# A change to a kernel

A Trainium2 kernel in raw Bass. Each change is traced through the code before it is run; then its result is given, and at the end why.

## The inputs

From the reference program:

~~~python
kernel_name = 'mk_gnn_resnorm_d4_gnn_r32_5e09a2'
~~~

The reference program's inputs, by name, type and shape:

~~~text
x: float32 [3125, 128]
src: int32 [50000]
dst: int32 [50000]
edge_attr_128: float32 [50000, 128]
L0_gnn_u: float32 [1, 64]
L0_gnn_W1a: float32 [256, 256]
L0_gnn_b1a: float32 [256]
L0_gnn_W1b: float32 [256, 256]
L0_gnn_b1b: float32 [256]
L0_gnn_W2a: float32 [384, 256]
L0_gnn_b2a: float32 [256]
L0_gnn_W2b: float32 [256, 128]
L0_gnn_b2b: float32 [128]
L1_gnn_W1: float32 [128, 128]
L1_gnn_att_src1: float32 [4, 32]
L1_gnn_att_dst1: float32 [4, 32]
L1_gnn_b1: float32 [128]
L1_gnn_W2: float32 [128, 128]
L1_gnn_att_src2: float32 [1, 128]
L1_gnn_att_dst2: float32 [1, 128]
L1_gnn_b2: float32 [128]
L2_gnn_Ws0: float32 [128, 256]
L2_gnn_Wn0: float32 [128, 256]
L2_gnn_b0: float32 [256]
L2_gnn_Ws1: float32 [256, 256]
L2_gnn_Wn1: float32 [256, 256]
L2_gnn_b1: float32 [256]
L2_gnn_Ws2: float32 [256, 128]
L2_gnn_Wn2: float32 [256, 128]
L2_gnn_b2: float32 [128]
L3_gnn_mlp_w: float32 [128, 128]
L3_gnn_mlp_b: float32 [128]
L3_gnn_scale: float32 [128]
~~~

## The kernel

This version passes the check below. Parts that the changes do not touch are left out, as marked.

~~~python
from contextlib import ExitStack
import concourse.bass as bass
from concourse import mybir
F32 = mybir.dt.float32
BF16 = mybir.dt.bfloat16
I32 = mybir.dt.int32
ALU = mybir.AluOpType
ACT = mybir.ActivationFunctionType
AX_X = mybir.AxisListType.X
P = 128
N_NODES, N_EDGES, D = 3125, 50000, 128
NB = -(-N_EDGES // P)
NT = 26
NODES = NT * P
S = NB + NT - 1
# ... lines 16 to 18 left out
CH = 98
NCH = 4
BCH = S // 4
COLS = 416
NCOL = NODES // COLS
PAD_NODE = NODES - 1
RING_GROUPS = {"mlp": 12, "sage0": 13, "sage1": 13, "sage2": 13}
RING_FIRST = {"mlp": 9, "sage0": 0, "sage1": 0, "sage2": 0}
# ... lines 27 to 29 left out
EPS = 1e-5
HEADS = 4
assert NG % UNROLL == 0 and UNROLL % 2 == 0 and S % (2 * G) == 0 and NCH * CH >= NB and NCOL * COLS == NODES and S <= 512 and NT * P > N_NODES + 1
assert all(n > LAG + 1 and NB + RING_FIRST[k] <= 16 * n * G for k, n in RING_GROUPS.items())
WEIGHTS = {"W1a": (2, 256), "W1bT": (2, 256), "W2a": (3, 256), "W2b": (2, 128), "gW1": (1, 128), "gW2": (1, 128),
# ... lines 35 to 42 stand in the diff
        out[name] = at
# ... lines 44 to 50 stand in the diff
SUMS = {"mlp": 2 * P + 1, "gat1": D + 2 * HEADS, "gat2": D + 2, "sage0": P, "sage1": 2 * P, "sage2": P, "pool": 2 * D}
# ... lines 52 to 60 stand in the diff
NPACK = -(-NT // 4)
TERMS = (384, 448)
def fills_read(upto, who):
    return sum(f[2] == who for f in FILLS[:upto])
def packs(per):
    return [list(range(a, min(a + per, NT))) for a in range(0, NT, per)]
SAGE = ["sage0", "sage1", "sage2"]
SQUARED = ["mlp", "gat1", "gat2", "sage0", "sage1", "sage2", "pool"]
SUMMED_ON_DVE = ["mlp", "gat1", "gat2", "sage1", "pool"]
def ring_counts():
    out, had = {}, [0] * max(RING_GROUPS.values())
    for k, n in RING_GROUPS.items():
        for j in range(NBG):
            had[j % n] += 16 * min(G, NB - j * G)
# ... lines 75 to 81 stand in the diff
        def sem(name):
            return ctx.enter_context(nc.semaphore(name))
        table = {k: nc.dram_tensor(f"table_{k}", (NODES, ROW[k]), F32, kind="Internal").ap() for k in PASSES}
        neg_rows = nc.dram_tensor("neg_rows", (S, P), BF16, kind="Internal").ap()
        rel_rows = nc.dram_tensor("rel_rows", (S, P), BF16, kind="Internal").ap()
        ps = ctx.enter_context(nc.psum_tensor("ps", [P, 8, 512], F32))
        big = sb("big", [P, 6, NODES])
        x_sb = sb("x_sb", [P, NT, D])
        xT = sb("xT", [P, NODES])
# ... lines 91 to 97 stand in the diff
        iota_i = sb("iota_i", [P, S], I32)
        iota = sb("iota", [P, S])
        part_i = sb("part_i", [P, 1], I32)
        part = sb("part", [P, 1])
        src_idx = sb("src_idx", [P, S], I32)
        dst_rel = sb("dst_rel", [P, S])
        last_rel = sb("last_rel", [P, S])
        tile_i = sb("tile_i", [1, S], I32)
        block_i = sb("block_i", [1, S], I32)
        slot_i = {"mlp": sb("slot_mlp", [1, S], I32), "sage": sb("slot_sage", [1, S], I32)}
        neg_one = sb("neg_one", [P, 1])
        src_block = sb("src_block", [P, NB], I32)
        zeros = sb("zeros", [1, 512])
        adst = sb("adst", [P, NT, 3 * HEADS], BF16)
        Wc = sb("Wc", [P, 2, 256])
        bc = sb("bc", [1, 256])
        gcat = {"gat1": sb("gcat1", [P, D + 2 * HEADS]), "gat2": sb("gcat2", [P, D + 2])}
        att_block = sb("att_block", [P, 2 * HEADS])
        head_mask = sb("head_mask", [P, HEADS])
        small = sb("small", [P, 8, NT * HEADS])
        stat = sb("stat", [P, 3, NT])
        inv_row = sb("inv_row", [P, NT])
# ... lines 120 to 157 left out
        sum_T = big[:, 0:3, :]
        def sum_rows(k):
            at = lo if k == "sage2" else 0
            return part_of_big(at, NT * SUMS[k]).rearrange("p (t f) -> p t f", t=NT)
        spare = big[:, 2, :]
        node_sums = ps[:, 0:7, :].rearrange("p a n -> p (a n)")[:, 0:NODES].rearrange("p (t f) -> p t f", t=NT)
        slot_f = {"mlp": ea_sb[0:1, 0, :, :].rearrange("p g e -> p (g e)")[:, 0:S], "sage": s_run[0:1, 0, 0:S]}
        over = {"mlp": ea_sb[0:1, 1, :, :].rearrange("p g e -> p (g e)")[:, 0:S], "sage": s_run[0:1, 1, 0:S]}
        big_rows = big[:, 3:5, :].rearrange("p a n -> p (a n)").rearrange("p (t f) -> p t f", t=NT)
        y_flat = y_sb[:, :, :].rearrange("p t f -> p (t f)")
        turned = y_flat[:, 0:2048].rearrange("p (b g f) -> p b g f", b=2, g=G)
        hp = y_flat[:, 2048:3072].rearrange("p (b n) -> p b n", b=2)
        hidden = h_sb[:, :, :].rearrange("p t f -> p (t f)")[:, 0:8 * COLS].rearrange("p (k u n) -> p k u n", k=2, u=4)
        flags = y_sb[0:1, :, :].rearrange("p t f -> p (t f)")
        def neg_node(m):
            return hidden[:, 0, m, :]
        def pos_node(m):
            return hidden[:, 1, m, :]
        def weight(name, c, m0=0, m=None):
# ... lines 177 to 185 stand in the diff
            return row.unsqueeze(1).to_broadcast([P, NT, D])
        def pick(t):
            return slice(t * P, (t + 1) * P)
        def pack_columns(u):
            tiles = packs(4)[u]
            return slice(tiles[0] * D, (tiles[-1] + 1) * D)
        edges_loaded, weights_loaded, x_loaded = sem("edges_loaded"), sem("weights_loaded"), sem("x_loaded")
# ... lines 193 to 203 left out
        fill_done, read_by = sem("fill_done"), {"act": sem("read_by_act"), "dve": sem("read_by_dve")}
# ... lines 205 to 215 left out
        y_half, y_made, row_summed = sem("y_half"), sem("y_made"), sem("row_summed")
        squares_summed = sem("squares_summed")
        sums_scaled = sem("sums_scaled")
        edges_weighed, loops_weighed, loops_added, attended = (
            sem("edges_weighed"), sem("loops_weighed"), sem("loops_added"), sem("attended"))
        totals_bounded, totals_inverted = sem("totals_bounded"), sem("totals_inverted")
        negative_ready, positive_ready = sem("negative_ready"), sem("positive_ready")
        agg_scaled = sem("agg_scaled")
        slots_ready, sums_read = sem("slots_ready"), sem("sums_read")
        ring_filled = [sem(f"ring_filled{q}") for q in range(max(RING_GROUPS.values()))]
# ... lines 226 to 231 stand in the diff
        edge_product, pre_ready, parts_ready, elu_ready = (
            sem("edge_product"), sem("pre_ready"), sem("parts_ready"), sem("elu_ready"))
        neg_loaded = [sem("neg_loaded0"), sem("neg_loaded1")]
        rel_loaded = [sem("rel_loaded0"), sem("rel_loaded1")]
        squares_ready, term_done, heads_turned = sem("squares_ready"), sem("term_done"), sem("heads_turned")
# ... lines 237 to 283 left out
        def _(sp):
            sp.dma_start(edges_in[0:CH, :], edges_i).then_inc(edges_loaded, 16)
            sp.dma_start(xT[:, :], xT_in).then_inc(x_loaded, 16)
            def write_parts(to, rows_sb, per, ready):
                units = packs(per)
                for i in range(TABLE_PARTS):
# ... lines 290 to 292 left out
                    sp.dma_start(to[:, tiles, :], rows_sb[:, tiles, :]).then_inc(table_written, 16)
# ... lines 294 to 345 left out
            for u, tiles in enumerate(packs(4)):
                sp.wait_ge(x_ready, 3 * NPACK + u + 1)
# ... lines 348 to 353 left out
        def _(pool):
# ... lines 355 to 357 left out
            def gather_pass(k, *freed):
                to, loaded = [rows[:, 0], rows[:, 1]], gathered
# ... lines 360 to 391 left out
        def _(pe):
# ... lines 393 to 400 left out
            def fill(name, u):
                n = FIRST_FILL[name] + u
                if n >= RING:
                    who = FILLS[n - RING][2]
                    pe.wait_ge(read_by[who], fills_read(n - RING + 1, who))
                return ps[:, n % RING, :]
            def row_products(name, per, width, terms, bias, wait_for=None):
                for u, tiles in enumerate(packs(per)):
                    bank = fill(name, u)
                    if wait_for:
                        wait_for(tiles)
                    for i, t in enumerate(tiles):
                        to = bank[:, i * width:(i + 1) * width]
                        for n, (act, w) in enumerate(terms):
                            mm = pe.matmul(to, act[:, pick(t)], w, start=(n == 0),
                                           stop=(n == len(terms) - 1 and bias is None))
                        if bias is not None:
                            mm = pe.matmul(to, ones[0:1, :], bias, start=False, stop=True)
                    mm.then_inc(fill_done, 1)
            def column_products(name, terms_of):
                for c in range(NCOL):
                    at = slice(c * COLS, (c + 1) * COLS)
                    for m in range(2):
                        bank = fill(name, 2 * c + m)
                        terms = terms_of(m)
                        for n, (w, act) in enumerate(terms):
                            mm = pe.matmul(bank[:, 0:COLS], w, act[:, at], start=(n == 0), stop=(n == len(terms) - 1))
                        mm.then_inc(fill_done, 1)
            def turn_rows(name, of, ready, before=0):
                for u, tiles in enumerate(packs(4)):
                    bank = fill(name, u)
                    pe.wait_ge(ready, before + u + 1)
# ... lines 433 to 439 stand in the diff
            pe.wait_ge(read_by["dve"], fills_read(FIRST_FILL["Wc"], "dve"))
            for n, k in enumerate((0, 1, 3)):
                for c in range(NCH):
                    mm = pe.matmul(ps[:, 2 + n, 0:S], edges_f[0:CH, k, c, :], sel[0:CH, c, :],
                                   start=(c == 0), stop=(c == NCH - 1))
                mm.then_inc(cols_moved, 1)
            for q in range(4):
                at = slice(q * BCH, (q + 1) * BCH)
                for n, k in enumerate((1, 2)):
                    for c in range(NCH):
                        pe.matmul(ps[0:BCH, 5 + q % 2, n * P:(n + 1) * P], sel[0:CH, c, at], edges_f[0:CH, k, c, :],
                                  start=(c == 0), stop=(c == NCH - 1))
                mm = pe.matmul(ps[0:BCH, 5 + q % 2, 2 * P:2 * P + 1], moved[0:NT - 1, at], ones[0:NT - 1, 0:1],
# ... lines 453 to 457 left out
            for m in range(2):
                bank = fill("Wc", m)
# ... lines 460 to 463 left out
            bank = fill("Wc", 2)
            for k in range(2):
                pe.matmul(bank[0:1, 0:256], weight("b1b", 0, k, 1), weight("W2a", 1 + k), start=(k == 0), stop=False)
            pe.wait_ge(read_by["dve"], fills_read(FIRST_FILL["Wc"] + 2, "dve"))
# ... lines 468 to 491 left out
            pe.wait_ge(read_by["dve"], fills_read(FIRST_FILL["mT"], "dve"))
# ... lines 493 to 499 left out
            for m in range(2):
                for u, tiles in enumerate(packs(4)):
                    bank = fill("mT", 7 * m + u)
# ... lines 503 to 505 left out
            for u, tiles in enumerate(packs(4)):
                bank = fill("flag", u)
# ... lines 508 to 510 left out
            pe.wait_ge(read_by["act"], fills_read(FIRST_FILL["hid0"], "act"))
# ... lines 512 to 515 left out
            def wait_for_hidden(tiles):
                pe.wait_ge(hid0_ready, 2 * -(-(tiles[-1] + 1) * P // COLS))
# ... lines 518 to 520 left out
            pe.wait_ge(read_by["act"], fills_read(FIRST_FILL["h1"], "act"))
            row_products("h1", 3, D + 2 * HEADS, [(xT, gcat["gat1"][:, :])], None)
            def softmax_pass(k):
# ... lines 524 to 528 left out
                def take(x, b):
# ... lines 530 to 534 left out
                    for j in range(G):
                        if heads:
                            mm = pe.transpose(ps[:, 2 + b, j * P:(j + 1) * P], rows[:, b, j, 0:D], ident[:, :])
                        else:
                            to = ps[:, b, j * P:(j + 1) * P]
# ... lines 540 to 616 left out
            pe.wait_ge(read_by["act"], fills_read(FIRST_FILL["gT"], "act"))
            softmax_pass("gat1")
            turn_rows("gT", lambda t: y_sb[:, t, :], g1_ready)
            pe.wait_ge(read_by["act"], fills_read(FIRST_FILL["h2"], "act"))
            row_products("h2", 3, D + 2, [(big[:, 3, :], gcat["gat2"][:, :])], None)
            pe.wait_ge(read_by["act"], fills_read(FIRST_FILL["x2T"], "act"))
# ... lines 623 to 629 left out
            def sum_pass(k):
# ... lines 631 to 633 left out
                for g in range(NG):
# ... lines 635 to 640 left out
                    def row(j, half):
                        return ring[:, bass.ds(slots_of[j], 1), half * P:(half + 1) * P].rearrange("p o f -> p (o f)")
                    for j in range(G):
                        to = node_sums[:, bass.ds(tiles[j], 1), :].rearrange("p o f -> p (o f)")
                        mm = pe.matmul(to, onehot[:, b, j, :], row(j, 0), start=False, stop=False, skip_group_check=True)
                    if k == "sage1":
                        if g:
                            pe.wait_ge(accumulated, sums_before(k) + G * g)
# ... lines 649 to 663 stand in the diff
            pe.wait_ge(agg_scaled, 2 * NPACK)
            for c in range(NCOL):
                at = slice(c * COLS, (c + 1) * COLS)
                for m in range(2):
                    bank = fill("sh1", 2 * c + m)
                    pe.matmul(bank[:, 0:COLS], weight("Ws1", 0, m * P, P), big[:, 4, at], start=True, stop=False)
                    for t in range(at.start // P, -(-at.stop // P)):
                        lo, hi = max(at.start, t * P), min(at.stop, (t + 1) * P)
                        pe.matmul(bank[:, lo - at.start:hi - at.start], (h_sb if m == 0 else y_sb)[:, t, 0:P],
                                  ident[:, lo - t * P:hi - t * P], start=False, stop=False)
                    pe.matmul(bank[:, 0:COLS], weight("Ws1", 1, m * P, P), big[:, 5, at], start=False, stop=True)\
# ... lines 675 to 686 stand in the diff
                pe.wait_ge(agg3_ready, u + 1)
                for i, t in enumerate(tiles):
                    mm = pe.transpose(bank[:, i * P:(i + 1) * P], y_sb[:, t, :], ident[:, :])
                mm.then_inc(fill_done, 1)
# ... lines 691 to 699 stand in the diff
            links = [0]
            def link(ins):
                links[0] += 1
# ... lines 703 to 709 stand in the diff
            fills = [0]
            def filled(name, u):
                n = FIRST_FILL[name] + u
                act.wait_ge(fill_done, n + 1)
                return ps[:, n % RING, :]
            def copy_rows(name, per, width, to, func=ACT.Copy):
                for u, tiles in enumerate(packs(per)):
                    bank = filled(name, u)[:, 0:len(tiles) * width].rearrange("p (t f) -> p t f", f=width)
                    act.activation(to[:, tiles[0]:tiles[-1] + 1, 0:width], bank, func).then_inc(read_by["act"], 1)
            def copy_turned(name, to):
                for u, tiles in enumerate(packs(4)):
                    bank = filled(name, u)
                    act.activation(to[:, tiles[0] * P:(tiles[-1] + 1) * P], bank[:, 0:len(tiles) * P], ACT.Copy)\
                       .then_inc(read_by["act"], 1)
            low = big[:, 0:2, :].rearrange("p a n -> p (a n)").rearrange("p (t f) -> p t f", t=NT)
            wide = big[:, 3:5, :].rearrange("p a n -> p (a n)").rearrange("p (t f) -> p t f", t=NT)
            def square_distances(k, x, b, values):
                if not early(x, 2):
                    act.wait_ge(summed, base[k] + x - 1)
                for j in range(G):
                    ins = act.activation(onehot[:, b, j, :], iota[:, 0:P], ACT.Square,
                                         bias=values[:, bass.ds(x * G + j, 1)], scale=-1.0)
                ins.then_inc(squares_ready, 1)
# ... lines 733 to 743 left out
            act.activation(mean, zeros, ACT.Copy, scale=0.0).then_inc(acc_zeroed, 1)
            def exponentials_of_hidden(g):
# ... lines 746 to 748 left out
                act.activation(halves[g % 2], pre(g % 2), ACT.Relu, scale=-1.0).then_inc(parts_ready, 1)
                act.wait_ge(parts_ready, 2 * g + 1)
                act.activation(halves[g % 2], halves[g % 2], ACT.Exp, scale=-1.0).then_inc(parts_ready, 1)
# ... lines 752 to 761 left out
            for u, tiles in enumerate(packs(4)):
                act.activation(flags[:, tiles[0] * P:(tiles[-1] + 1) * P],
                               filled("flag", u)[0:1, 0:len(tiles) * P], ACT.Copy).then_inc(read_by["act"], 1)
            low_bias = small[:, 0, 0:2]
            link(act.mul(low_bias, weight("b2a", 0), -1.0))
            def low_exp(u):
                act.wait_ge(hid0_parts, 2 * u + 1)
                act.activation(neg_node(u % 4), neg_node(u % 4), ACT.Exp, scale=-1.0).then_inc(hid0_parts, 1)
            for c in range(NCOL):
                for m in range(2):
                    u = 2 * c + m
                    bank = filled("hid0", u)
                    if u >= 4:
                        act.wait_ge(hid0_ready, u - 3)
                    act.activation(neg_node(u % 4), bank[:, 0:COLS], ACT.Relu, bias=low_bias[:, m:m + 1],
                                   scale=-1.0).then_inc(hid0_parts, 1)
# ... lines 778 to 780 left out
            def norm(n):
                for u in range(NPACK):
                    act.wait_ge(centered, (n - 1) * NPACK + u + 1)
                    at = pack_columns(u)
                    act.activation(spare[:, at], y_flat[:, at], ACT.Square).then_inc(squared, 1)
                act.wait_ge(var_ready, n)
                act.activation(stat[:, 1, :], stat[:, 2, :], ACT.Sqrt).then_inc(rooted, 1)
# ... lines 788 to 790 left out
            def softmax_pass(k):
# ... lines 792 to 811 left out
                def exponentials(x, b):
# ... lines 813 to 815 left out
                    act.activation(gaps[:, b, 0, :], rise[:, b, :], ACT.Relu).then_inc(gaps_split, 1)
                    act.activation(gaps[:, b, 1, :], rise[:, b, :], ACT.Relu, scale=-1.0).then_inc(gaps_split, 1)
                    act.wait_ge(gaps_split, 2 * (at + x + 1))
                    act.activation(gaps[:, b], gaps[:, b], ACT.Exp, scale=-1.0).then_inc(exp_ready, 1)
# ... lines 820 to 836 left out
            for step in range(NPACK + 1):
                if step < NPACK:
                    at = pack_columns(step)
                    act.wait_ge(attended, step + 1)
                    act.activation(spare[:, at], y_flat[:, at], ACT.Relu, scale=-1.0).then_inc(negative_ready, 1)
                if step:
                    at = pack_columns(step - 1)
                    act.wait_ge(negative_ready, step)
                    act.activation(spare[:, at], spare[:, at], ACT.Exp, scale=-1.0).then_inc(g_low, 1)
            copy_turned("gT", big[:, 3, :])
            copy_rows("h2", 3, D + 2, h_sb)
            softmax_pass("gat2")
            norm(2)
            copy_turned("x2T", xT)
            def relu_columns(name, bias, to):
                for c in range(NCOL):
                    for m in range(2):
                        bank = filled(name, 2 * c + m)
                        act.activation(big[:, to + m, c * COLS:(c + 1) * COLS], bank[:, 0:COLS], ACT.Relu,
                                       bias=weight(bias, 0)[:, m:m + 1]).then_inc(read_by["act"], 1)
            def mark_pass(k):
                for g in range(NG):
                    square_distances(k, g, g % 2, dst_rel)
# ... lines 860 to 866 stand in the diff
            copy_rows("p2", 4, D, h_sb)
            mark_pass("sage2")
            norm(3)
            softmax_pass("pool")
# ... lines 871 to 878 stand in the diff
            links = [0]
            def link(ins):
                links[0] += 1
                ins.then_inc(dve_link, 1)
# ... lines 883 to 885 left out
            link(dve.memset(ones[:, :], 1.0))
# ... lines 887 to 892 left out
            link(dve.tensor_scalar(ends[:, :], iota[:, 0:NT], float(P), float(P), ALU.mult, ALU.add))
            for c in range(NCH):
                dve.tensor_scalar(chunk_part[:, c:c + 1], part[:, :], float(c * CH), None, ALU.add)
                ins = dve.tensor_scalar(below[0:CH, c, :], ends[0:CH, :], edges_f[0:CH, 1, c, P - 1:P], None, ALU.is_gt)
            ins.then_inc(below_ready, 1)
# ... lines 898 to 902 left out
            dve.tensor_copy(tile_i[:, :], ps[0:1, 1, 0:S])
            dve.tensor_scalar(tile_f[:, :], ps[:, 1, 0:S], float(P), None, ALU.mult)
            link(dve.tensor_tensor(block_f[:, :], iota[:, :], ps[:, 1, 0:S], ALU.subtract))
            dve.tensor_copy(block_i[:, :], block_f[0:1, :])
            for c in range(NCH):
                ins = dve.tensor_scalar(sel[0:CH, c, :], block_f[0:CH, :], chunk_part[0:CH, c:c + 1], None, ALU.is_equal)
            ins.then_inc(sel_ready, 1)
            def find_slots(k):
                n = RING_GROUPS[{"mlp": "mlp", "sage": "sage0"}[k]] * G
# ... lines 912 to 914 left out
                for m in (8, 4, 2, 1):
                    link(dve.tensor_scalar(over[k], slot_f[k], float(m * n), float(-m * n), ALU.is_ge, ALU.mult))
                    link(dve.tensor_tensor(slot_f[k], slot_f[k], over[k], ALU.add))
                dve.tensor_copy(slot_i[k][:, :], slot_f[k]).then_inc(slots_ready, 1)
            def filled(name, u):
# ... lines 920 to 926 stand in the diff
                                  spread("b1a").unsqueeze(1).to_broadcast([P, len(tiles), 256]), ALU.add)\
                   .then_inc(read_by["dve"], 1)
            dve.wait_ge(cols_moved, 1)
            dve.tensor_copy(src_idx[:, 0:S], ps[:, 2, 0:S]).then_inc(src_ready, 1)
            dve.wait_ge(cols_moved, 3)
            dve.tensor_tensor(dst_rel[:, :], ps[:, 3, 0:S], tile_f[:, :], ALU.subtract)
            link(dve.tensor_copy(moved_last, ps[:, 4, 0:S]))
            link(dve.tensor_tensor(last_f[:, :], ps[:, 3, 0:S], moved_last, ALU.not_equal))
            link(dve.scalar_tensor_tensor(last_rel[:, :], dst_rel[:, :], 1.0, last_f[:, :], ALU.add, ALU.mult))
            link(dve.tensor_scalar(last_rel[:, :], last_rel[:, :], -1.0, None, ALU.add))
            dve.drain().then_inc(tables_ready, 1)
            for q in range(4):
                dve.wait_ge(rows_moved, q + 1)
                bank = ps[0:BCH, 5 + q % 2, :]
                link(dve.tensor_scalar(tile_col[0:BCH, q:q + 1], bank[:, 2 * P:2 * P + 1], float(P), None, ALU.mult))
                link(dve.tensor_copy(row_f[0:BCH, q, 0, :], bank[:, P:2 * P]))
                link(dve.tensor_tensor(row_f[0:BCH, q, 0, :], bank[:, 0:P], row_f[0:BCH, q, 0, :], ALU.not_equal))
                dve.tensor_scalar(row_b[0:BCH, q, 0, :], row_f[0:BCH, q, 0, :], NEG, None, ALU.mult)
                ins = dve.tensor_scalar(row_b[0:BCH, q, 1, :], bank[:, 0:P], tile_col[0:BCH, q:q + 1], None,
                                        ALU.subtract)
                ins.then_inc(rows_ready_parts, 1)
# ... lines 948 to 950 left out
            for i in range(2):
                dve.tensor_scalar(att_block[:, i * HEADS:(i + 1) * HEADS], head_mask[:, :],
                                  weight("att1", 0, i, 1), None, ALU.mult).then_inc(terms_built, 1)
            dve.wait_ge(terms_built, 2)
            dve.sem_inc(att_built, 1)
            for m in range(2):
                dve.tensor_copy(Wc[:, m, :], filled("Wc", m)[:, 0:256]).then_inc(read_by["dve"], 1)
            dve.tensor_copy(bc[:, :], filled("Wc", 2)[0:1, 0:256]).then_inc(read_by["dve"], 1)
            dve.tensor_copy(gcat["gat1"][:, D:D + 2 * HEADS], filled("att", 0)[:, 0:2 * HEADS])\
               .then_inc(read_by["dve"], 1)
            dve.tensor_copy(gcat["gat2"][:, D:D + 2], filled("att", 1)[:, 0:2]).then_inc(read_by["dve"], 1)
# ... lines 962 to 966 left out
            def adding(k, g, tiles, bank_of, acc):
                def add(j):
                    to = acc(tiles[j])
# ... lines 970 to 972 left out
                    dve.tensor_tensor(to, to, bank_of(j), ALU.add).then_inc(accumulated, 1)
# ... lines 974 to 982 left out
            def add_node_terms(g):
# ... lines 984 to 987 left out
                for j in range(G):
                    ins = dve.tensor_tensor(pre(g % 2)[:, j:j + 1, :], pre(g % 2)[:, j:j + 1, :],
                                            ring_of("mlp")[:, bass.ds(slots_of[j], 1), :], ALU.add)
                ins.then_inc(pre_ready, 1)
# ... lines 992 to 1017 left out
            dve.sem_inc(mean_ready, 1)
            dve.wait_ge(x_rows_loaded, 16)
            for c in range(NCOL):
# ... lines 1021 to 1025 left out
                for m in range(2):
                    u = 2 * c + m
                    dve.wait_ge(hid0_parts, 2 * (u + 1))
                    dve.wait_ge(read_by["act"], fills_read(FIRST_FILL["hid0"] + u + 1, "act"))
# ... lines 1030 to 1034 left out
            def of_pack(u):
                return slice(packs(4)[u][0], packs(4)[u][-1] + 1)
            def bank_rows(name, u):
                return filled(name, u)[:, 0:len(packs(4)[u]) * D].rearrange("p (t f) -> p t f", f=D)
            def pause(u):
# ... lines 1040 to 1045 left out
            def norm(n, *makers):
                first = (n - 1) * NPACK
                def sum_rows_of(u):
                    dve.wait_ge(y_made, first + u + 1)
                    dve.tensor_reduce(stat[:, 0, of_pack(u)], y_sb[:, of_pack(u), :], AX_X, ALU.add)\
                       .then_inc(row_summed, 1)
                def center(u):
                    dve.wait_ge(row_summed, first + u + 1)
                    dve.scalar_tensor_tensor(y_sb[:, of_pack(u), :], per_node(stat[:, 0, of_pack(u)]), 1.0 / D,
                                             y_sb[:, of_pack(u), :], ALU.mult, ALU.subtract).then_inc(centered, 1)
                def sum_squares(u):
                    dve.wait_ge(squared, first + u + 1)
                    dve.tensor_reduce(stat[:, 2, of_pack(u)], spare.rearrange("p (t f) -> p t f", t=NT)[:, of_pack(u), :],
                                      AX_X, ALU.add).then_inc(squares_summed, 1)
                in_packs(*makers, sum_rows_of, center, pause, sum_squares)
                dve.wait_ge(squares_summed, first + NPACK)
                dve.tensor_scalar(stat[:, 2, :], stat[:, 2, :], 1.0 / D, EPS, ALU.mult, ALU.add).then_inc(var_ready, 1)
                dve.wait_ge(rooted, n)
                link(dve.reciprocal(stat[:, 0, :], stat[:, 1, :]))
                for u in range(NPACK):
                    dve.scalar_tensor_tensor(x_sb[:, of_pack(u), :], y_sb[:, of_pack(u), :], -1.0,
                                             per_node(stat[:, 0, of_pack(u)]), ALU.mult, ALU.mult).then_inc(x_ready, 1)
                dve.wait_ge(x_ready, first + NPACK)
# ... lines 1069 to 1072 left out
            def wait_for_join(u):
                dve.wait_ge(read_by["dve"], fills_read(FIRST_FILL["out0"] + u + 1, "dve"))
                dve.sem_inc(y_made, 1)
            norm(1, join_mlp, wait_for_join)
            def split_terms(k):
# ... lines 1078 to 1086 left out
                dve.sem_inc(adst_ready, 1)
            def softmax_pass(k):
# ... lines 1089 to 1102 left out
                def weigh(x, b):
# ... lines 1104 to 1107 left out
                    dve.tensor_tensor(hp[:, b, :], value, gaps[:, b, 1, :], ALU.mult).then_inc(hp_ready, 1)
# ... lines 1109 to 1113 left out
                def run_products(x, b):
                    dve.wait_ge(hp_ready, at + x + 1)
                    dve.tensor_tensor_scan(w_run[:, b, :], gaps[:, b, 0, :], hp[:, b, :], w_run[:, 1 - b, G * P - 1:G * P],
                                           ALU.mult, ALU.add).then_inc(run_ready, 1)
# ... lines 1118 to 1194 left out
            def attention_output(k, acc, bias):
# ... lines 1196 to 1233 left out
                def add_bias(u):
                    dve.wait_ge(loops_added, first + u + 1)
                    row = spread(bias).unsqueeze(1).to_broadcast([P, len(packs(4)[u]), D])
# ... lines 1237 to 1239 left out
            dve.wait_ge(read_by["act"], fills_read(FIRST_FILL["gT"], "act"))
# ... lines 1241 to 1245 left out
            def join_elu(u):
                dve.wait_ge(positive_ready, u + 1)
                dve.scalar_tensor_tensor(y_sb[:, of_pack(u), :],
                                         spare.rearrange("p (t f) -> p t f", t=NT)[:, of_pack(u), :], -1.0,
                                         y_sb[:, of_pack(u), :], ALU.add, ALU.add).then_inc(g1_ready, 1)
            in_packs(*attention_output("gat1", softmax_pass("gat1"), "gb1"), pause, pause, positive_side, join_elu)
            dve.wait_ge(read_by["act"], fills_read(FIRST_FILL["x2T"], "act"))
            split_terms("gat2")
            def join_attention(u):
                dve.wait_ge(attended, NPACK + u + 1)
                dve.tensor_tensor(y_sb[:, of_pack(u), :], y_sb[:, of_pack(u), :], x_sb[:, of_pack(u), :], ALU.add)\
                   .then_inc(y_made, 1)
            norm(2, *attention_output("gat2", softmax_pass("gat2"), "gb2"), join_attention)
# ... lines 1259 to 1265 left out
            def add_wide(g):
                tiles = step_values(mybir.EngineType.DVE, tile_i, g, NT - 1)
                dve.wait_ge(summed, base["sage1"] + g + 1)
                accumulate("sage1", g, tiles, lambda j: ps[:, 7, j * P:(j + 1) * P].unsqueeze(1),
                           lambda t: y_sb[:, bass.ds(t, 1), :])
            def scaled_sums(u, to):
# ... lines 1272 to 1282 stand in the diff
            for u in range(NPACK):
                link(scaled_sums(u, h_sb))
                dve.tensor_tensor(y_sb[:, of_pack(u), :], y_sb[:, of_pack(u), :], per_node(inv_row[:, of_pack(u)]),
                                  ALU.mult).then_inc(agg_scaled, 1)
# ... lines 1287 to 1303 stand in the diff
            acc = softmax_pass("pool")
            def totals(u):
                return acc[:, of_pack(u), D:2 * D]
            def bound_totals(u):
                dve.tensor_scalar(totals(u), totals(u), 1.0, None, ALU.max).then_inc(totals_bounded, 1)
            def invert_totals(u):
                dve.wait_ge(totals_bounded, u + 1)
                dve.reciprocal(totals(u), totals(u)).then_inc(totals_inverted, 1)
            def divide(u):
# ... lines 1313 to 1328 stand in the diff
    n = NCH * CH * P
    src = np.zeros(n, np.int32)
    src[:N_EDGES] = a["src"]
    src_blocks = np.ascontiguousarray(src[:NB * P].reshape(NB, P).T)
    dst = np.full(n + 2, PAD_NODE, np.int32)
# ... lines 1334 to 1337 left out
    edges_i = np.ascontiguousarray(np.stack(tables).reshape(4, NCH, CH, P).transpose(2, 0, 1, 3)).reshape(CH, -1)
    ea = np.zeros((NB * P, D), np.float32)
    ea[:N_EDGES] = a["edge_attr_128"]
    ea_blocks = np.ascontiguousarray(ea.reshape(NB, P, D).transpose(0, 2, 1))
    x_rows = np.zeros((NODES, D), np.float32)
    x_rows[:N_NODES] = a["x"]
    def head_last(w, axis):
        shape = list(w.shape)
        if w.shape == (HEADS, D // HEADS):
            return w.T
        cut_shape = shape[:axis] + [HEADS, D // HEADS] + shape[axis + 1:]
        return np.swapaxes(w.reshape(cut_shape), axis, axis + 1).reshape(shape)
    gW1, gW2 = head_last(a["L1_gnn_W1"], 1), head_last(a["L1_gnn_W2"], 0)
    weights = {"W1a": a["L0_gnn_W1a"], "W1bT": a["L0_gnn_W1b"].T, "W2a": a["L0_gnn_W2a"], "W2b": a["L0_gnn_W2b"],
               "gW1": gW1, "gW2": gW2, "gW1T": gW1.T, "gW2T": gW2.T, "b1b": a["L0_gnn_b1b"].reshape(2, P).T,
               "att1": np.stack([head_last(a["L1_gnn_att_src1"], 0).reshape(P),
                                 head_last(a["L1_gnn_att_dst1"], 0).reshape(P)], axis=1),
               "att2": np.stack([a["L1_gnn_att_src2"].reshape(P), a["L1_gnn_att_dst2"].reshape(P)], axis=1),
 "Ws0": a["L2_gnn_Ws0"], "Wn0": a["L2_gnn_Wn0"],
               "Ws1": a["L2_gnn_Ws1"], "Wn1": a["L2_gnn_Wn1"], "Ws2": a["L2_gnn_Ws2"], "Wn2": a["L2_gnn_Wn2"],
               "mlpT": a["L3_gnn_mlp_w"].T, "b2a": a["L0_gnn_b2a"].reshape(2, P).T,
               "sb0": a["L2_gnn_b0"].reshape(2, P).T, "sb1": a["L2_gnn_b1"].reshape(2, P).T}
# ... lines 1360 to 1372 stand in the diff
    import concourse.bacc as _bacc
    from concourse import mybir as _mybir
    from concourse.bass_utils import run_bass_kernel_spmd as _run
    nc = _bacc.Bacc("TRN2", target_bir_lowering=False, num_devices=1)
# ... lines 1377 to 1381 left out
    program(nc, *args)
    r = _run(nc, [arrays], core_ids=[0])
    return r.results[0]["out_0"]
~~~

## The check

Each version is built for the chip and then run in the instruction-level simulator with its race detector on. The run must end, and the outputs must be finite and agree with the reference within bounds. A version can fail by a data race, a semaphore race, a deadlock, NaN or inf, wrong values, a read of memory that it has not written, or a refusal by the build. The simulator fills memory that was never written with NaN and refuses most reads of bytes that still belong to an earlier tile.

## Change 1, to the kernel above

~~~diff
--- before.py
+++ after.py
@@ -35,8 +35,7 @@
            "gW1T": (1, 128), "gW2T": (1, 128), "att1": (1, 2), "att2": (1, 2), "b1b": (1, 2),
            "Ws0": (1, 256), "Wn0": (1, 256), "Ws1": (2, 256), "Wn1": (2, 256), "Ws2": (2, 128), "Wn2": (2, 128),
            "mlpT": (1, 128), "b2a": (1, 2), "sb0": (1, 2), "sb1": (1, 2)}
-BIAS_ROWS = {"sb2": 128, "mlp_b": 128}
-SPREAD_ROWS = {"b1a": 256, "b2b": 128, "gb1": 128, "gb2": 128, "scale": 128}
+SPREAD_ROWS = {"sb2": 128, "mlp_b": 128, "b1a": 256, "b2b": 128, "gb1": 128, "gb2": 128, "scale": 128}
 def offsets(sizes):
     at, out = 0, {}
     for name, n in sizes.items():
@@ -44,7 +43,6 @@
         at += n
     return out, at
 W_AT, W_COLS = offsets({k: c * n for k, (c, n) in WEIGHTS.items()})
-B_AT, B_COLS = offsets(BIAS_ROWS)
 R_AT, R_COLS = offsets(SPREAD_ROWS)
 PASSES = ["mlp", "gat1", "gat2", "sage0", "sage1", "sage2", "pool"]
 ROW = {"mlp": 256, "gat1": D + HEADS, "gat2": D + 1, "sage0": 128, "sage1": 256, "sage2": 128, "pool": 128}
@@ -52,9 +50,9 @@
 SOFTMAX = {"gat1": (0, HEADS), "gat2": (1, 1), "pool": (2, 0)}
 STAGES = [("tab0", 13, "dve"), ("Wc", 3, "dve"), ("att", 2, "dve"), ("mT", 14, "act"), ("flag", 7, "act"),
           ("hid0", 16, "act"), ("out0", 7, "dve"), ("x1T", 7, "act"), ("h1", 9, "act"),
-          ("gT", 7, "act"), ("h2", 9, "act"), ("x2T", 7, "act"), ("aT", 7, "act"), ("sh0", 16, "act"), ("p1", 13, "act"),
-          ("sh1", 16, "act"), ("p2", 7, "act"), ("out2", 7, "dve"), ("last", 14, "act")]
-FILLS = [(name, u, who) for name, n, who in STAGES for u in range(n)]
+          ("gT", 7, "act"), ("h2", 9, "act"), ("x2T", 7, "act"), ("aT", 7, "act"), ("sh0", 16, "dve"), ("p1", 13, "act"),
+          ("sh1", 16, "act"), ("p2", 7, "act"), ("last", 14, "act dve")]
+FILLS = [(name, u, who.split()[u % len(who.split())]) for name, n, who in STAGES for u in range(n)]
 FIRST_FILL = {name: [f[0] for f in FILLS].index(name) for name, _, _ in STAGES}
 RING = 4
 TABLE_PARTS = 4
@@ -75,7 +73,7 @@
             out[k, j] = had[j % n]
     return out
 RING_COUNT = ring_counts()
-def program(nc, edges_i, src_blocks, ea_blocks, x_rows, xT_in, wpack, bpack, rpack, out):
+def program(nc, edges_i, src_blocks, ea_blocks, x_rows, xT_in, wpack, rpack, out):
     with ExitStack() as ctx:
         def sb(name, shape, dt=F32):
             return ctx.enter_context(nc.sbuf_tensor(name, shape, dt))
@@ -91,7 +89,6 @@
         h_sb = sb("h_sb", [P, NT, D + 2 * HEADS])
         y_sb = sb("y_sb", [P, NT, D])
         w_sb = sb("w_sb", [P, W_COLS])
-        b_sb = sb("b_sb", [1, B_COLS])
         r_sb = sb("r_sb", [P, R_COLS])
         ident = sb("ident", [P, P])
         ones = sb("ones", [P, P])
@@ -177,9 +174,6 @@
             n = WEIGHTS[name][1]
             at = W_AT[name] + c * n + m0
             return w_sb[:, at:at + (n - m0 if m is None else m)]
-        def bias_row(name, m0=0, m=None):
-            at = B_AT[name] + m0
-            return b_sb[0:1, at:at + (BIAS_ROWS[name] - m0 if m is None else m)]
         def spread(name):
             return r_sb[:, R_AT[name]:R_AT[name] + SPREAD_ROWS[name]]
         def over_tiles(row):
@@ -226,6 +220,7 @@
         src_loaded = sem("src_loaded")
         agg3_ready = sem("agg3_ready")
         out_written = sem("out_written")
+        self_done, self_read, hidden_ready = sem("self_done"), sem("self_read"), sem("hidden_ready")
         gathered = [sem("gathered0"), sem("gathered1")]
         onehot_ready, summed, accumulated = sem("onehot_ready"), sem("summed"), sem("accumulated")
         ea_loaded = [sem("ea_loaded0"), sem("ea_loaded1")]
@@ -433,7 +428,7 @@
                     for i, t in enumerate(tiles):
                         mm = pe.transpose(bank[:, i * P:(i + 1) * P], of(t), ident[:, :])
                     mm.then_inc(fill_done, 1)
-            pe.wait_ge(weights_loaded, 48)
+            pe.wait_ge(weights_loaded, 32)
             pe.wait_ge(x_loaded, 16)
             pe.wait_ge(sel_ready, 1)
             row_products("tab0", 2, 256, [(xT, weight("W1a", 0))], None)
@@ -649,15 +644,31 @@
                         for j in range(G):
                             mm = pe.matmul(ps[:, 7, j * P:(j + 1) * P], onehot[:, b, j, :], row(j, 1), start=True, stop=True)
                     mm.then_inc(summed, 1)
+                    if k == "sage0" and g % 6 == 5 and g // 6 < 2 * NCOL:
+                        column_self_term(g // 6)
+                    if k == "sage2" and g % 12 == 11 and g // 12 < NPACK:
+                        row_self_term(g // 12)
+            def column_self_term(u):
+                if u:
+                    pe.wait_ge(self_read, u)
+                c, m = divmod(u, 2)
+                pe.matmul(ps[:, 7, 0:COLS], weight("Ws0", 0, m * P, P), xT[:, c * COLS:(c + 1) * COLS],
+                          start=True, stop=True).then_inc(self_done, 1)
+            def row_self_term(u):
+                pe.wait_ge(self_read, 2 * NCOL + u)
+                for i, t in enumerate(packs(4)[u]):
+                    to = ps[:, 7, i * D:(i + 1) * D]
+                    pe.matmul(to, big[:, 0, pick(t)], weight("Ws2", 0), start=True, stop=False)
+                    mm = pe.matmul(to, big[:, 1, pick(t)], weight("Ws2", 1), start=False, stop=True)
+                mm.then_inc(self_done, 1)
             pe.wait_ge(slots_ready, 2)
             pe.wait_ge(read_by["act"], fills_read(FIRST_FILL["aT"], "act"))
             sum_pass("sage0")
             pe.wait_ge(sums_read, NPACK)
             turn_rows("aT", lambda t: y_sb[:, t, :], agg_scaled)
             pe.wait_ge(read_by["act"], fills_read(FIRST_FILL["sh0"], "act"))
-            column_products("sh0", lambda m: [(weight("Ws0", 0, m * P, P), xT),
-                                              (weight("Wn0", 0, m * P, P), sum_T[:, 0, :])])
-            pe.wait_ge(read_by["act"], fills_read(FIRST_FILL["p1"], "act"))
+            column_products("sh0", lambda m: [(weight("Wn0", 0, m * P, P), sum_T[:, 0, :])])
+            pe.wait_ge(hidden_ready, 2 * NCOL)
             row_products("p1", 2, 256, [(big[:, 4, :], weight("Wn1", 0)), (big[:, 5, :], weight("Wn1", 1))], None)
             pe.wait_ge(read_by["act"], fills_read(FIRST_FILL["sh1"], "act"))
             sum_pass("sage1")
@@ -675,12 +686,9 @@
                       .then_inc(fill_done, 1)
             pe.wait_ge(read_by["act"], fills_read(FIRST_FILL["p2"], "act"))
             row_products("p2", 4, D, [(big[:, 0, :], weight("Wn2", 0)), (big[:, 1, :], weight("Wn2", 1))], None)
-            pe.wait_ge(read_by["act"], fills_read(FIRST_FILL["out2"], "act"))
+            pe.wait_ge(read_by["act"], fills_read(FIRST_FILL["last"], "act"))
             sum_pass("sage2")
             pe.wait_ge(sums_read, 3 * NPACK)
-            row_products("out2", 4, D, [(big[:, 0, :], weight("Ws2", 0)), (big[:, 1, :], weight("Ws2", 1))],
-                         bias_row("sb2"))
-            pe.wait_ge(read_by["dve"], fills_read(FIRST_FILL["last"], "dve"))
             softmax_pass("pool")
             for u, tiles in enumerate(packs(4)):
                 bank = fill("last", 2 * u)
@@ -691,9 +699,7 @@
                 bank = fill("last", 2 * u + 1)
                 pe.wait_ge(read_by["act"], fills_read(FIRST_FILL["last"] + 2 * u + 1, "act"))
                 for i, t in enumerate(tiles):
-                    to = bank[:, i * D:(i + 1) * D]
-                    pe.matmul(to, xT[:, pick(t)], weight("mlpT", 0), start=True, stop=False)
-                    mm = pe.matmul(to, ones[0:1, :], bias_row("mlp_b"), start=False, stop=True)
+                    mm = pe.matmul(bank[:, i * D:(i + 1) * D], xT[:, pick(t)], weight("mlpT", 0), start=True, stop=True)
                 mm.then_inc(fill_done, 1)
         @block.scalar
         def _(act):
@@ -703,7 +709,6 @@
                 ins.then_inc(act_link, 1)
                 act.wait_ge(act_link, links[0])
             act.dma_start(w_sb[:, :], wpack).then_inc(weights_loaded, 16)
-            act.dma_start(b_sb[:, :], bpack).then_inc(weights_loaded, 16)
             act.dma_start(r_sb[:, :], rpack.rearrange("o n -> (o n)").partition_broadcast(P)).then_inc(weights_loaded, 16)
             act.dma_start(src_block[:, :], src_blocks).then_inc(src_loaded, 16)
             act.dma_start(x_sb[:, :, :], x_rows.rearrange("(t p) f -> p t f", p=P)).then_inc(x_rows_loaded, 16)
@@ -860,7 +865,11 @@
                     mark_edges(k, g, g % 2)
             mark_pass("sage0")
             copy_turned("aT", big[:, 0, :])
-            relu_columns("sh0", "sb0", 4)
+            for c in range(NCOL):
+                for m in range(2):
+                    at = big[:, 4 + m, c * COLS:(c + 1) * COLS]
+                    act.wait_ge(read_by["dve"], fills_read(FIRST_FILL["sh0"] + 2 * c + m + 1, "dve"))
+                    act.activation(at, at, ACT.Relu).then_inc(hidden_ready, 1)
             copy_rows("p1", 2, 256, low)
             mark_pass("sage1")
             relu_columns("sh1", "sb1", 0)
@@ -871,8 +880,6 @@
             for u, tiles in enumerate(packs(4)):
                 at = pack_columns(u)
                 act.activation(xT[:, at], filled("last", 2 * u)[:, 0:len(tiles) * P], ACT.Copy).then_inc(read_by["act"], 1)
-                act.activation(y_flat[:, at], filled("last", 2 * u + 1)[:, 0:len(tiles) * D], ACT.Relu)\
-                   .then_inc(read_by["act"], 1)
             norm(4)
         @block.vector
         def _(dve):
@@ -920,7 +927,7 @@
                 n = FIRST_FILL[name] + u
                 dve.wait_ge(fill_done, n + 1)
                 return ps[:, n % RING, :]
-            dve.wait_ge(weights_loaded, 48)
+            dve.wait_ge(weights_loaded, 32)
             for u, tiles in enumerate(packs(2)):
                 dve.tensor_tensor(big_rows[:, tiles[0]:tiles[-1] + 1, :],
                                   filled("tab0", u).rearrange("p (t f) -> p t f", t=2)[:, 0:len(tiles), :],
@@ -1272,11 +1279,21 @@
                 return dve.tensor_tensor(to[:, of_pack(u), 0:D], node_sums[:, of_pack(u), :],
                                          per_node(inv_row[:, of_pack(u)]), ALU.mult)
             dve.sem_inc(acc_zeroed, 1)
+            for u in range(2 * NCOL):
+                c, m = divmod(u, 2)
+                dve.wait_ge(self_done, u + 1)
+                dve.tensor_scalar(big[:, 4 + m, c * COLS:(c + 1) * COLS], ps[:, 7, 0:COLS],
+                                  weight("sb0", 0)[:, m:m + 1], None, ALU.add).then_inc(self_read, 1)
             sum_pass("sage0")
             for u in range(NPACK):
                 scaled_sums(u, y_sb).then_inc(agg_scaled, 1)
             dve.wait_ge(agg_scaled, NPACK)
             dve.sem_inc(sums_read, NPACK)
+            dve.wait_ge(self_read, 2 * NCOL)
+            for u in range(2 * NCOL):
+                c, m = divmod(u, 2)
+                at = big[:, 4 + m, c * COLS:(c + 1) * COLS]
+                dve.tensor_tensor(at, filled("sh0", u)[:, 0:COLS], at, ALU.add).then_inc(read_by["dve"], 1)
             dve.wait_ge(read_by["act"], fills_read(FIRST_FILL["sh0"], "act"))
             zero("sage1", y_sb[:, :, :])
             sum_pass("sage1")
@@ -1287,17 +1304,21 @@
             dve.wait_ge(agg_scaled, 2 * NPACK)
             dve.sem_inc(sums_read, NPACK)
             dve.sem_inc(acc_zeroed, 1)
-            dve.wait_ge(read_by["act"], fills_read(FIRST_FILL["out2"], "act"))
+            dve.wait_ge(read_by["act"], fills_read(FIRST_FILL["last"], "act"))
+            for u, tiles in enumerate(packs(4)):
+                dve.wait_ge(self_done, 2 * NCOL + u + 1)
+                row = spread("sb2").unsqueeze(1).to_broadcast([P, len(tiles), D])
+                bank = ps[:, 7, 0:len(tiles) * D].rearrange("p (t f) -> p t f", f=D)
+                dve.tensor_tensor(y_sb[:, of_pack(u), :], bank, row, ALU.add).then_inc(self_read, 1)
+            dve.wait_ge(self_read, 2 * NCOL + NPACK)
             sum_pass("sage2")
-            for u in range(NPACK):
-                scaled_sums(u, y_sb).then_inc(sums_scaled, 1)
-            dve.wait_ge(sums_scaled, NPACK)
-            dve.sem_inc(sums_read, NPACK)
             def join_sage(u):
-                dve.tensor_tensor(y_sb[:, of_pack(u), :], bank_rows("out2", u), y_sb[:, of_pack(u), :], ALU.add)\
-                   .then_inc(read_by["dve"], 1)
+                for t in packs(4)[u]:
+                    ins = dve.scalar_tensor_tensor(y_sb[:, t, :], node_sums[:, t, :], inv_row[:, t:t + 1], y_sb[:, t, :],
+                                                   ALU.mult, ALU.add)
+                ins.then_inc(sums_read, 1)
             def add_residual(u):
-                dve.wait_ge(read_by["dve"], fills_read(FIRST_FILL["out2"] + u + 1, "dve"))
+                dve.wait_ge(sums_read, 2 * NPACK + u + 1)
                 dve.scalar_tensor_tensor(y_sb[:, of_pack(u), :], y_sb[:, of_pack(u), :], 0.0, x_sb[:, of_pack(u), :],
                                          ALU.max, ALU.add).then_inc(y_made, 1)
             norm(3, join_sage, add_residual)
@@ -1313,16 +1334,21 @@
                 dve.wait_ge(totals_inverted, u + 1)
                 dve.tensor_tensor(y_sb[:, of_pack(u), :], acc[:, of_pack(u), 0:D], totals(u), ALU.mult)\
                    .then_inc(agg3_ready, 1)
+            def add_mlp_bias(u):
+                bank = filled("last", 2 * u + 1)[:, 0:len(packs(4)[u]) * D].rearrange("p (t f) -> p t f", f=D)
+                row = spread("mlp_b").unsqueeze(1).to_broadcast([P, len(packs(4)[u]), D])
+                dve.tensor_tensor(y_sb[:, of_pack(u), :], bank, row, ALU.add).then_inc(read_by["dve"], 1)
             def scale_output(u):
-                dve.wait_ge(read_by["act"], fills_read(FIRST_FILL["last"] + 2 * u + 2, "act"))
+                dve.wait_ge(read_by["dve"], fills_read(FIRST_FILL["last"] + 2 * u + 2, "dve"))
                 row = spread("scale").unsqueeze(1).to_broadcast([P, len(packs(4)[u]), D])
-                dve.tensor_tensor(y_sb[:, of_pack(u), :], y_sb[:, of_pack(u), :], row, ALU.mult).then_inc(y_half, 1)
+                dve.scalar_tensor_tensor(y_sb[:, of_pack(u), :], y_sb[:, of_pack(u), :], 0.0, row, ALU.max, ALU.mult)\
+                   .then_inc(y_half, 1)
             def add_both_residuals(u):
                 dve.wait_ge(y_half, u + 1)
                 dve.scalar_tensor_tensor(y_sb[:, of_pack(u), :], x_sb[:, of_pack(u), :], 2.0, y_sb[:, of_pack(u), :],
                                          ALU.mult, ALU.add).then_inc(y_made, 1)
             dve.wait_ge(table_written, 16 * 7 * TABLE_PARTS)
-            norm(4, bound_totals, invert_totals, divide, pause, scale_output, add_both_residuals)
+            norm(4, bound_totals, invert_totals, divide, pause, add_mlp_bias, scale_output, add_both_residuals)
 def lay_out(inputs):
     import numpy as np
     a = {k: np.asarray(v) for k, v in inputs.items()}
@@ -1360,13 +1386,11 @@
     cols = []
     for name, (c, m) in WEIGHTS.items():
         cols.append(weights[name].reshape(c, P, m).transpose(1, 0, 2).reshape(P, c * m))
-    bias = {"sb2": a["L2_gnn_b2"],
-            "mlp_b": a["L3_gnn_mlp_b"]}
-    spread = {"b1a": a["L0_gnn_b1a"], "b2b": a["L0_gnn_b2b"], "gb1": head_last(a["L1_gnn_b1"], 0), "gb2": a["L1_gnn_b2"], "scale": a["L3_gnn_scale"]}
+    spread = {"sb2": a["L2_gnn_b2"], "mlp_b": a["L3_gnn_mlp_b"],
+              "b1a": a["L0_gnn_b1a"], "b2b": a["L0_gnn_b2b"], "gb1": head_last(a["L1_gnn_b1"], 0), "gb2": a["L1_gnn_b2"], "scale": a["L3_gnn_scale"]}
     return {
         "edges_i": edges_i, "src_blocks": src_blocks, "ea_blocks": ea_blocks, "x_rows": x_rows, "xT_in": np.ascontiguousarray(x_rows.T),
         "wpack": np.ascontiguousarray(np.concatenate(cols, axis=1)),
-        "bpack": np.concatenate([bias[k].reshape(-1) for k in BIAS_ROWS]).reshape(1, -1),
         "rpack": np.concatenate([spread[k].reshape(-1) for k in SPREAD_ROWS]).reshape(1, -1),
     }
 def kernel(**inputs):
~~~

### Trace

1. Hunks in order.
 - `BIAS_ROWS` and `b_sb` go. `sb2` and `mlp_b` move into `r_sb` and `rpack`.
 - STAGES: `sh0` is read by DVE, `out2` is gone, and `last` alternates act/dve.
 - New semaphores: `self_done`, `self_read`, `hidden_ready`.
 - `weights_loaded` target goes from 48 to 32.
 - PE: self terms into bank 7 inside sage0 and sage2. `sh0` has one term, p1 waits on `hidden_ready`, `out2` is removed, and `last` odd has one matmul.
 - ACT: in-place Relu on `big[:,4:6]`; the odd `last` reader is gone.
 - DVE: drains of bank 7 into `big[:,4:6]` (sage0) and `y_sb` (sage2), the `sh0` add, a new `join_sage`, and `add_mlp_bias`.
 - Host: arrays repacked.

2. Constants. NB=391, S=416. `hp` has 512 columns per half for G*P, so G=4 and NG=104. NCOL=8, NPACK=7 (six packs of 4, one of 2).

3. Loads. `weights_loaded` now gets `w_sb` and `r_sb`, 16 each, so 32 means both have fully landed. PE and DVE wait for 32. Any other waiter would be in omitted lines; no printed wait for 48 remains. `r_sb` grows by 256 floats and the `[1,256]` `b_sb`, which also reserved 1 KiB per partition, goes. Space is unchanged. `SPREAD_ROWS` order matches the concatenation through its keys. The signature loses `bpack`, and so does the dictionary.

4. Trip counts in sage0. `g % 6 == 5 and g // 6 < 16` fires at g=5 (u=0), g=53 (u=8) and g=95 (u=15): 16 terms. In sage2, `g % 12 == 11 and g // 12 < 7` fires at g=11 (u=0), 47 (u=3), 83 (u=6): 7 terms. Both fit inside 104 steps.

5. Does bank 7 collide with the open accumulation? `node_sums` is the first 3328 columns of banks 0 to 6, ending halfway through bank 6. The self term writes `ps[:, 7, ...]`. `start=True` clears bits only in its own 2 KiB bank, as the Trainium skill's PSUM page states, so the `start=False` sums in banks 0..6 keep theirs. In `row_self_term` each tile finishes its two matmuls before the next tile's start clears the bank. A completed neighbour keeps its data.

6. Bank 7 handshake, sage0. PE u=0 writes without waiting; `self_done`=1; DVE waits 1, reads, `self_read`=1. PE u=1 waits 1. PE u=15 waits 15. DVE ends at 16. In sage2 PE u=0 waits `2 * NCOL + 0`=16, and u=6 waits 22. DVE waits 17..23 on `self_done`, then `self_read`=23. Sage1's own bank 7 writes start after PE has waited `hidden_ready` 16, which follows every sage0 drain. The sage1 reads of bank 7 precede `agg_scaled` 14, which PE waited for before sh1. Was bank 7 busy before sage0? PE first waits for the x2T copies, which come after norm(2) on DVE, and so after gat2.

7. Can DVE's blocking loops stall PE? In sage0 DVE sits until g=95. PE needs marks from ACT (`mark_pass("sage0")`) and gathers; DVE increments `acc_zeroed` before the loop. `SUMMED_ON_DVE` excludes sage0 and sage2, and `square_distances` waits on PE's `summed`. DVE's `sum_pass` body is omitted, but by the printed list it adds nothing for these passes. In sage2 `acc_zeroed` is again incremented first. No printed cycle.

8. `big[:,4:6]` written during sage0. The old code wrote them only after the pass. Earlier users, `big_rows`/`wide` over 3:5, belong to phases that norm(2) closes. Where the sage0 gather ring sits is in omitted lines. Sage1 has 52 slots of 256 floats, 13312, exactly four sixths of `big` if it lies there, while 4:6 must survive sage1 because sh1 reads `big[:, 4, at]` and `big[:, 5, at]`. A ring placed at 0:4 would fit that, but sage0's placement is not printed. This remains the main unseen risk.

9. sh0. DVE waits `self_read` 16, then `filled("sh0", u)` plus `at` into `at`: one PSUM input, one SBUF, fp32, in place. ACT waits `fills_read(FIRST_FILL["sh0"] + u + 1, "dve")` on `read_by["dve"]`, which counts exactly u+1 sh0 reads, then applies Relu and increments `hidden_ready`. PE's `fill("sh0", 4)` waits for DVE's read of u=0; `fill("p1", 0)` waits for sh0 u=12 through `who`="dve". p1 waits 16, so both halves are rectified. The sum Ws0·x + sb0 + Wn0·agg is intact, with bias `weight("sb0", 0)[:, m:m+1]` per partition.

10. DVE then zeroes `y_sb` after waiting on all aT copies, which follow the PE transposes of `y_sb`. Safe.

11. Sage2. DVE waits for every p2 copy before writing `y_sb`; PE issued p2 after the sh1 matmuls that read `y_sb`, and matmuls complete in order. The row self term reads `big[:,0:2]`, the sh1 result, which had to survive sage2 before too. `join_sage` takes `node_sums[:, t, :]` (PSUM), `inv_row[:, t:t+1]` (pointer scalar), `y_sb[:, t, :]`: legal, and inside one bank. It waits on `self_read` 23 beforehand. `sums_read`: 7, 14, then 15..21; `add_residual(u)` waits 14+u+1. PE waits 21 before the pool pass reuses banks 0, 1 and 4..7, replacing the removed out2 wait. The in-order DVE increment on the last tile covers the earlier ones, since the queue is strict FIFO.

12. Is a scale lost? sum·inv + (self + bias), then max 0 plus x: the same formula as before.

13. `last`. u even act, u odd dve. PE fills 0 (needs `agg3_ready` 1), ACT copies to `xT`, PE waits for act count base+1 and fills 1. DVE `add_mlp_bias(0)` waits for that fill, overwrites `y_sb` pack 0 whose transposes precede it, and increments dve. `scale_output(0)` waits `fills_read(first+2,"dve")`, exactly base+1. u=3: fill 7 waits for dve's read of fill 3, from u=1. u=6: fill 13 waits for fill 9, from u=4. Relu moves into `0.0 ... ALU.max, ALU.mult`, the same result.

14. Pipeline cycle? With one pack per stage step, `divide(6)` falls at step 8 and `sum_squares(0)` at step 10. ACT needs fill 12 before it squares. Fill 12 needs `divide(6)` and fill 11, which needs `add_mlp_bias(3)`, step 7. Both precede step 10, so the added stage creates no deadlock. `in_packs` itself is omitted.

15. Semaphore identity. `self_done` comes from PE only, `self_read` and `sums_read` from DVE only, `hidden_ready` from ACT only. All rise monotonically with one producer, so no wait can be met by a foreign increment. `sums_scaled` has no printed waiter left.

16. Weighing. No printed line gives a fault. The riskiest new access is DVE's early write of `big[:,4:6]` during sage0, whose ring neighbour is unseen. PE's bank 7 reuse is closed by `pe.wait_ge(self_read, u)` and the `2 * NCOL + u` form. The forecast is a pass, with a residual chance of a data race on `big`.

Verdict before the run: it passes the check (chance of passing: 80 in 100).

### Result

The version passed the check. It also gave the right result on a Trainium2 chip.

## Why change 1 passed

A near version failed with a data race:

~~~text
PsumBankConflict: PSUM bank conflict (core 0): PE WRITE(ps) and the earlier DVE READ(ps) both use PSUM bank 0, partitions 0-31, and nothing orders them: the earlier instruction is DVE instruction #4399 and engine PE is only synchronized with DVE instructions through #4398.
Prior Instruction I-58764 : DVE TensorTensor wait:S[fill_done]>=109 out=[dt.float32@big_set+13312:[[19968, 128], [1, 416]]] in=[dt.float32@ps_set:[[4096, 128], [1, 416]], dt.float32@big_set+13312:[[19968, 128], [1, 416]]] op=AluOpType.add  update:S[self_added]++1
[cut]
~~~

From that version to this one:

~~~diff
--- before.py
+++ after.py
@@ -221,6 +221,5 @@
         agg3_ready = sem("agg3_ready")
         out_written = sem("out_written")
-        self_done, self_read, self_added, hidden_ready = (
-            sem("self_done"), sem("self_read"), sem("self_added"), sem("hidden_ready"))
+        self_done, self_read, hidden_ready = sem("self_done"), sem("self_read"), sem("hidden_ready")
         gathered = [sem("gathered0"), sem("gathered1")]
         onehot_ready, summed, accumulated = sem("onehot_ready"), sem("summed"), sem("accumulated")
@@ -870,5 +869,5 @@
                 for m in range(2):
                     at = big[:, 4 + m, c * COLS:(c + 1) * COLS]
-                    act.wait_ge(self_added, 2 * c + m + 1)
+                    act.wait_ge(read_by["dve"], fills_read(FIRST_FILL["sh0"] + 2 * c + m + 1, "dve"))
                     act.activation(at, at, ACT.Relu).then_inc(hidden_ready, 1)
             copy_rows("p1", 2, 256, low)
@@ -1295,6 +1294,5 @@
                 c, m = divmod(u, 2)
                 at = big[:, 4 + m, c * COLS:(c + 1) * COLS]
-                dve.tensor_tensor(at, filled("sh0", u)[:, 0:COLS], at, ALU.add).then_inc(self_added, 1)
-                dve.sem_inc(read_by["dve"], 1)
+                dve.tensor_tensor(at, filled("sh0", u)[:, 0:COLS], at, ALU.add).then_inc(read_by["dve"], 1)
             dve.wait_ge(read_by["act"], fills_read(FIRST_FILL["sh0"], "act"))
             zero("sage1", y_sb[:, :, :])
~~~

The place that could most easily break is the reuse of the PSUM ring for `sh0`. PE's `fill("sh0", 4)` rewrites bank 0 once `read_by["dve"]` shows that DVE has read fill 0. The line that keeps it right is `dve.tensor_tensor(at, filled("sh0", u)[:, 0:COLS], at, ALU.add).then_inc(read_by["dve"], 1)`: the count comes from the reading instruction itself and so means that it completed.

The near version put `self_added` on the add and raised the ring's count with a separate `dve.sem_inc(read_by["dve"], 1)`, with no wait between. Its message names the add with `fill_done>=109` into `big_set+13312`. The stages before `sh0` total 108 fills, so this is u=0, in bank 108 % 4 = 0, and 13312 = 4·3328 is `big[:, 4]`. PE was synchronized only through #4398, while the add is #4399. The message does not name the PE instruction; it is likely the first matmul of `sh0` u=4, fill 112.

The rule is the skill's PSUM page: a semaphore increment attached to the producing engine instruction fires on its completion, while a trailing sequencer instruction does not by itself signal completion. The message agrees. With one count on the add, ACT's Relu can wait on the same `read_by["dve"]`.

The trace in hindsight. The forecast was right. Step 9 decided it: it recounted the `sh0` handshake and had `fill("sh0", 4)` wait for DVE's read of u=0. It did not say that the increment rides on the add, which is the point where the near version broke. Step 16 put the main risk elsewhere, in the early writes of `big[:,4:6]`.



Step 8 rested on the unprinted placement of the sage0 ring, step 7 on the omitted body of `sum_pass`, and step 14 on the omitted `in_packs`. Step 11 also leaves open which wait in that body orders `join_sage`'s reads of `node_sums` after PE's last sums. The pass with the race detector on settles these doubts for the simulator. The right result on the chip agrees but proves no ordering.

To carry over. When a change moves a PSUM bank's reader to another engine, check that the count which frees the bank is attached to the reading instruction or to a later compute instruction of its engine, or that a wait on that instruction's completion or a drain precedes any separate `sem_inc`.
